# A change to a kernel

A Trainium2 kernel in Tile for eight cores. Each change is traced through the code before it is run; then its result is given, and at the end why.

## The inputs

From the reference program:

~~~python
kernel_name = 'mk_decoder_postln_d1_seqx_r4_678064'
~~~

The reference program's inputs, by name, type and shape, before any split over the cores:

~~~text
x: bfloat16 [16, 100, 512]
ctx_2048: bfloat16 [16, 361, 512]
mask_1xSxS2_ff0: bfloat16 [1, 100, 361]
L0_attn_w_q: bfloat16 [512, 512]
L0_attn_w_k: bfloat16 [512, 512]
L0_attn_w_v: bfloat16 [512, 512]
L0_attn_w_o: bfloat16 [512, 512]
L0_xattn_Wq: bfloat16 [512, 2048]
L0_xattn_bq: bfloat16 [2048]
L0_xattn_Wk: bfloat16 [512, 512]
L0_xattn_bk: bfloat16 [512]
L0_xattn_Wv: bfloat16 [512, 512]
L0_xattn_bv: bfloat16 [512]
L0_xattn_Wo: bfloat16 [2048, 512]
L0_xattn_qn_w: bfloat16 [128]
L0_xattn_kn_w: bfloat16 [128]
L0_ffn_router_w: bfloat16 [512, 8]
L0_ffn_router_b: bfloat16 [8]
L0_ffn_expert_w: bfloat16 [8, 512, 512]
L0_ffn_expert_b: bfloat16 [8, 512]
L0_ffn_proj_w: bfloat16 [512, 512]
L0_ffn_proj_b: bfloat16 [512]
L0_ffn_norm_w: bfloat16 [512]
~~~

## The kernel

This version passes the check below.

~~~python
import concourse.tile as tile
from concourse import mybir
F32 = mybir.dt.float32
BF = mybir.dt.bfloat16
ACT = mybir.ActivationFunctionType
OP = mybir.AluOpType
AX = mybir.AxisListType
S = 100
E = 361
D = 512
NH = 16
NB = 2
T = NB * S
ETILES = [(0, 121), (121, 120), (241, 120)]
def input_shard_spec():
    ax = ("core_a", "core_b", "hbm")
    return {"x": (ax, None, None), "ctx_2048": (ax, None, None)}
def kernel(tc, ins, outs):
    nc = tc.nc
    out = outs[0]
    with nc.allow_low_precision(reason="bf16 matmul operands"), \
            tc.sbuf_pool(name="const", bufs=1) as cp, \
            tc.sbuf_pool(name="wts", bufs=1) as wp, \
            tc.sbuf_pool(name="act", bufs=1) as ap, \
            tc.sbuf_pool(name="work", bufs=2) as wk, \
            tc.psum_pool(name="ps", bufs=2) as ps:
        def pmm(shape=(128, 512), dt=F32):
            return ps.tile(list(shape), dt, tag="mm", name="pmm")
        def psc(shape, dt=F32):
            return ps.tile(list(shape), dt, tag="sc", name="psc")
        def ppt(shape, dt=F32):
            return ps.tile(list(shape), dt, tag="pt", name="ppt")
        def pac(shape, dt=F32):
            return ps.tile(list(shape), dt, tag="ac", name="pac")
        x_sb = ap.tile([S, NB, D], BF, name="x_sb")
        nc.sync.dma_start(out=x_sb[:], in_=ins["x"].rearrange("b s d -> s b d"))
        wT = {}
        for n in ("w_q", "w_k", "w_v"):
            t = wp.tile([128, 4, D], BF, name=n + "T", tag=n[0:3] + "T")
            nc.sync.dma_start_transpose(out=t[:], in_=ins["L0_attn_" + n][:, :])
            wT[n] = t
        ctx_sb = ap.tile([121, NB, 3, D], BF, name="ctx_sb")
        for b in range(NB):
            for j, (e0, en) in enumerate(ETILES):
                nc.sync.dma_start(out=ctx_sb[:en, b, j, :], in_=ins["ctx_2048"][b, e0:e0 + en, :])
        wk_sb = wp.tile([128, 4, D], BF, name="wk_sb", tag="wk_sb")
        nc.sync.dma_start(out=wk_sb[:], in_=ins["L0_xattn_Wk"].rearrange("(c p) n -> p c n", p=128))
        wv_sb = wp.tile([128, 4, D], BF, name="wv_sb", tag="wv_sb")
        nc.sync.dma_start(out=wv_sb[:], in_=ins["L0_xattn_Wv"].rearrange("(c p) n -> p c n", p=128))
        t = wp.tile([128, 4, D], BF, name="w_oT", tag="w_oT")
        nc.sync.dma_start_transpose(out=t[:], in_=ins["L0_attn_w_o"][:, :])
        wT["w_o"] = t
        prm = cp.tile([64, 128], BF, name="prm")
        nc.gpsimd.memset(prm[:], 0.0)
        rows = 0
        prow = {}
        for n, r in (("L0_xattn_bq", 16), ("L0_xattn_bk", 4), ("L0_xattn_bv", 4), ("L0_xattn_qn_w", 1), ("L0_xattn_kn_w", 1)):
            nc.gpsimd.dma_start(out=prm[rows:rows + r, :], in_=ins[n].rearrange("(r p) -> r p", p=128))
            prow[n] = rows
            rows += r
        nc.gpsimd.dma_start(out=prm[rows:rows + 32, :], in_=ins["L0_ffn_expert_b"].rearrange("e (r p) -> (e r) p", p=128))
        prow["expert_b"] = rows
        mask_bf = cp.tile([S, E], BF, name="mask_bf")
        nc.gpsimd.dma_start(out=mask_bf[:], in_=ins["mask_1xSxS2_ff0"][0, :, :])
        rw_bf = cp.tile([128, 4, 8], BF, name="rw_bf")
        nc.gpsimd.dma_start(out=rw_bf[:], in_=ins["L0_ffn_router_w"].rearrange("(c p) e -> p c e", p=128))
        rb_bf = cp.tile([1, 8], BF, name="rb_bf")
        nc.gpsimd.dma_start(out=rb_bf[:], in_=ins["L0_ffn_router_b"][:].unsqueeze(0))
        pb_bf = cp.tile([1, D], BF, name="pb_bf")
        nc.gpsimd.dma_start(out=pb_bf[:], in_=ins["L0_ffn_proj_b"][:].unsqueeze(0))
        nw_bf = cp.tile([S, D], BF, name="nw_bf")
        nc.gpsimd.dma_start(out=nw_bf[:], in_=ins["L0_ffn_norm_w"][:].partition_broadcast(S))
        wq_sb = wp.tile([128, 4, 2048], BF, name="wq_sb", tag="wq_sb")
        for c in range(4):
            nc.sync.dma_start(out=wq_sb[:, c, :], in_=ins["L0_xattn_Wq"][c * 128:(c + 1) * 128, :])
        wo_sb = wp.tile([128, 16, D], BF, name="wo_sb")
        wo_v = ins["L0_xattn_Wo"].rearrange("(c p) n -> p c n", p=128)
        for c in range(4):
            nc.sync.dma_start(out=wo_sb[:, 4 * c:4 * c + 4, :], in_=wo_v[:, 4 * c:4 * c + 4, :])
        ew_sb = []
        for e in range(8):
            t = wp.tile([128, 4, D], BF, name=f"ew{e}", tag=("ew0", "ew1", "w_qT", "w_kT", "w_vT", "wk_sb", "wv_sb", "w_oT")[e])
            nc.sync.dma_start(out=t[:], in_=ins["L0_ffn_expert_w"][e].rearrange("(c p) n -> p c n", p=128))
            ew_sb.append(t)
        pw_sb = wp.tile([128, 4, D], BF, name="pw_sb")
        nc.sync.dma_start(out=pw_sb[:], in_=ins["L0_ffn_proj_w"].rearrange("(c p) n -> p c n", p=128))
        idf = cp.tile([128, 128], F32, name="idf")
        nc.gpsimd.memset(idf[:], 0.0)
        nc.gpsimd.affine_select(out=idf[:], in_=idf[:], compare_op=OP.not_equal, fill=1.0, base=0,
                                pattern=[[-1, 128]], channel_multiplier=1)
        idb = cp.tile([128, 128], BF, name="idb")
        nc.vector.tensor_copy(idb[:], idf[:])
        caus = cp.tile([S, 4, S], BF, name="caus")
        nc.gpsimd.memset(caus[:], 0.0)
        nc.gpsimd.affine_select(out=caus[:], in_=caus[:], compare_op=OP.is_ge, fill=-1e30, base=0,
                                pattern=[[0, 4], [-1, S]], channel_multiplier=1)
        onesd = cp.tile([128, 128], BF, name="onesd")
        nc.vector.memset(onesd[:], 1.0 / 128.0)
        ones = cp.tile([1, 128], BF, name="ones")
        nc.vector.memset(ones[:], 1.0)
        eps6 = cp.tile([128, 1], F32, name="eps6")
        nc.vector.memset(eps6[:], 1e-6)
        eps5 = cp.tile([128, 1], F32, name="eps5")
        nc.vector.memset(eps5[:], 1e-5)
        rw_f = cp.tile([128, 4, 8], F32, name="rw_f")
        nc.vector.tensor_copy(rw_f[:], rw_bf[:])
        pp = ppt([128, 64], BF)
        nc.tensor.transpose(pp[:], prm[:], idb[:64, :64])
        prmT = cp.tile([128, 64], F32, name="prmT")
        nc.vector.tensor_copy(prmT[:], pp[:])
        bq = prmT[:, prow["L0_xattn_bq"]:prow["L0_xattn_bq"] + 16]
        bk = prmT[:, prow["L0_xattn_bk"]:prow["L0_xattn_bk"] + 4]
        bv = prmT[:, prow["L0_xattn_bv"]:prow["L0_xattn_bv"] + 4]
        eb = prmT[:, prow["expert_b"]:prow["expert_b"] + 32]
        gqk = cp.tile([128, 1], F32, name="gqk")
        nc.vector.scalar_tensor_tensor(out=gqk[:], in0=prmT[:, 24:25], scalar=float(128 ** -0.5),
                                       in1=prmT[:, 25:26], op0=OP.mult, op1=OP.mult)
        flip = [0]
        def evac(o, i):
            flip[0] ^= 1
            if flip[0]:
                nc.vector.tensor_copy(o, i)
            else:
                nc.scalar.copy(o, i)
        xT = ap.tile([128, 4, T], BF, name="xT")
        for b in range(NB):
            p = ppt([128, 4, S], BF)
            for c in range(4):
                nc.tensor.transpose(p[:, c, :], x_sb[:, b, c * 128:(c + 1) * 128], idb[:S, :S])
            evac(xT[:, :, b * S:(b + 1) * S], p[:])
        qT = ap.tile([128, 4, T], BF, name="qT")
        kT = ap.tile([128, 4, T], BF, name="kT")
        for dst, w in ((qT, wT["w_q"]), (kT, wT["w_k"])):
            for m2 in range(2):
                p = pmm((128, 2, T))
                for m1 in range(2):
                    m = 2 * m2 + m1
                    for c in range(4):
                        nc.tensor.matmul(p[:, m1, :], w[:, c, m * 128:(m + 1) * 128], xT[:, c, :],
                                         start=(c == 0), stop=(c == 3))
                if dst is qT:
                    nc.scalar.mul(dst[:, 2 * m2:2 * m2 + 2, :], p[:], float(32 ** -0.5))
                else:
                    nc.vector.tensor_copy(dst[:, 2 * m2:2 * m2 + 2, :], p[:])
        va = ap.tile([S, NB, NH, 33], BF, name="va")
        nc.gpsimd.memset(va[:], 1.0)
        for b in range(NB):
            p = pmm((S, NH, 32))
            for c in range(4):
                nc.tensor.matmul(p[:].rearrange("s h d -> s (h d)"), xT[:, c, b * S:(b + 1) * S], wT["w_v"][:, c, :],
                                 start=(c == 0), stop=(c == 3))
            evac(va[:, b, :, 0:32], p[:])
        cT = ap.tile([128, 4, NB, E], BF, name="cT")
        for b in range(NB):
            for j, (e0, en) in enumerate(ETILES):
                p = ppt([128, 4, 122], BF)
                for c in range(4):
                    nc.tensor.transpose(p[:, c, :en], ctx_sb[:en, b, j, c * 128:(c + 1) * 128], idb[:en, :en])
                evac(cT[:, :, b, e0:e0 + en], p[:, :, :en])
        oT = ap.tile([128, 4, T], BF, name="oT")
        x1 = []
        x1T = ap.tile([128, 4, T], BF, name="x1T")
        def layernorm_stats(r, eps):
            st = wk.tile([S, 6], F32, name="st")
            nc.vector.bn_stats(st[:], r)
            mv = wk.tile([S, 2], F32, name="mv")
            nc.vector.bn_aggr(mv[:], st[:])
            l = wk.tile([S, 1], F32, name="lnv")
            nc.scalar.activation(l[:], mv[:, 1:2], ACT.Ln, bias=eps[:S, :])
            rs = wk.tile([S, 1], F32, name="rsd")
            nc.scalar.activation(rs[:], l[:], ACT.Exp, scale=-0.5)
            return mv, rs
        for b in range(NB):
            bs = slice(b * S, (b + 1) * S)
            po = [pac([S, 8, 33]) for _ in range(2)]
            for g in range(4):
                p = psc([S, 4, S])
                nc.tensor.matmul(p[:].rearrange("q h k -> q (h k)"), idb[:S, :S], caus[:].rearrange("q h k -> q (h k)"),
                                 start=True, stop=False, skip_group_check=True)
                rp = slice(32 * g, 32 * g + 32)
                for c in range(4):
                    nc.tensor.matmul(p[:, c, :], qT[rp, c, bs], kT[rp, c, bs], start=False, stop=(c == 3),
                                     skip_group_check=True)
                mx = wk.tile([S, 4], F32, name="mx")
                nc.vector.tensor_reduce(mx[:], p[:], axis=AX.X, op=OP.max)
                t = wk.tile([S, 4, S], BF, name="tsub")
                nc.vector.tensor_tensor(t[:], p[:], mx[:].unsqueeze(2).to_broadcast([S, 4, S]), op=OP.subtract)
                pe = wk.tile([S, 4, S], BF, name="pexp")
                nc.scalar.activation(pe[:], t[:], ACT.Exp)
                pt = ppt([S, 4, S], BF)
                for c in range(4):
                    nc.tensor.transpose(pt[:, c, :], pe[:, c, :], idb[:S, :S])
                pts = wk.tile([S, 4, S], BF, name="pts")
                evac(pts[:], pt[:])
                for c in range(4):
                    h = 4 * c + g
                    nc.tensor.matmul(po[h // 8][:, h % 8, :], pts[:, c, :], va[:, b, h, :], start=True, stop=True,
                                     skip_group_check=True)
            o_sb = wk.tile([S, NH, 32], BF, name="o_sb")
            for hf in range(2):
                rs = wk.tile([S, 8, 1], F32, name="rs8")
                nc.vector.reciprocal(rs[:], po[hf][:, :, 32:33])
                nc.vector.tensor_tensor(o_sb[:, 8 * hf:8 * hf + 8, :], po[hf][:, :, 0:32],
                                        rs[:].to_broadcast([S, 8, 32]), op=OP.mult)
            p = ppt([128, 4, S], BF)
            for c in range(4):
                nc.tensor.transpose(p[:, c, :], o_sb[:].rearrange("s h d -> s (h d)")[:, c * 128:(c + 1) * 128], idb[:S, :S])
            evac(oT[:, :, bs], p[:])
            p = pmm((S, D))
            for c in range(4):
                nc.tensor.matmul(p[:], oT[:, c, bs], wT["w_o"][:, c, :], start=(c == 0), stop=(c == 3))
            r = wk.tile([S, D], F32, name="r")
            nc.vector.tensor_tensor(r[:], p[:], x_sb[:, b, :], op=OP.add)
            mv, rs = layernorm_stats(r[:], eps5)
            xb = wk.tile([S, D], BF, name="xb")
            nc.vector.tensor_scalar(xb[:], r[:], mv[:, 0:1], rs[:], op0=OP.subtract, op1=OP.mult)
            xf = ap.tile([S, D], F32, name=f"x1f{b}")
            nc.gpsimd.tensor_scalar(xf[:], r[:], mv[:, 0:1], rs[:], op0=OP.subtract, op1=OP.mult)
            x1.append(xf)
            p = ppt([128, 4, S], BF)
            for c in range(4):
                nc.tensor.transpose(p[:, c, :], xb[:, c * 128:(c + 1) * 128], idb[:S, :S])
            evac(x1T[:, :, bs], p[:])
        kxT = ap.tile([128, 4, NB, E], BF, name="kxT")
        v_sb = ap.tile([121, NB, 3, D], BF, name="v_sb")
        for b in range(NB):
            for g in range(4):
                p = pmm((128, E))
                for c in range(4):
                    nc.tensor.matmul(p[:], wk_sb[:, c, g * 128:(g + 1) * 128], cT[:, c, b, :], start=(c == 0), stop=(c == 3))
                kr = wk.tile([128, E], BF, name="kr")
                nc.vector.tensor_scalar(kr[:], p[:], bk[:, g:g + 1], None, op0=OP.add)
                sq = wk.tile([128, E], BF, name="ksq")
                nc.scalar.activation(sq[:], p[:], ACT.Square, bias=bk[:, g:g + 1])
                p2 = pmm((128, E))
                nc.tensor.matmul(p2[:], onesd[:], sq[:], start=True, stop=True)
                ln = wk.tile([128, E], F32, name="kln")
                nc.scalar.activation(ln[:], p2[:], ACT.Ln, bias=eps6[:])
                rk = wk.tile([128, E], BF, name="krs")
                nc.scalar.activation(rk[:], ln[:], ACT.Exp, scale=-0.5)
                nc.vector.tensor_tensor(kxT[:, g, b, :], kr[:], rk[:], op=OP.mult)
            for j, (e0, en) in enumerate(ETILES):
                p = pmm((121, D))
                for c in range(4):
                    nc.tensor.matmul(p[:en, :], cT[:, c, b, e0:e0 + en], wv_sb[:, c, :], start=(c == 0), stop=(c == 3))
                evac(v_sb[:en, b, j, :], p[:en, :])
        qxT = ap.tile([128, NH, T], BF, name="qxT")
        for h2 in range(8):
            p = pmm((128, 2, T))
            for hh in range(2):
                h = 2 * h2 + hh
                for c in range(4):
                    nc.tensor.matmul(p[:, hh, :], wq_sb[:, c, h * 128:(h + 1) * 128], x1T[:, c, :], start=(c == 0), stop=(c == 3))
            qr = wk.tile([128, 2, T], BF, name="qr")
            sq = wk.tile([128, 2, T], BF, name="qsq")
            for hh in range(2):
                h = 2 * h2 + hh
                nc.vector.tensor_scalar(qr[:, hh, :], p[:, hh, :], bq[:, h:h + 1], gqk[:], op0=OP.add, op1=OP.mult)
                nc.scalar.activation(sq[:, hh, :], p[:, hh, :], ACT.Square, bias=bq[:, h:h + 1])
            p2 = pmm((128, 2, T))
            nc.tensor.matmul(p2[:].rearrange("p a t -> p (a t)"), onesd[:], sq[:].rearrange("p a t -> p (a t)"), start=True, stop=True)
            ln = wk.tile([128, 2, T], F32, name="qln")
            nc.scalar.activation(ln[:], p2[:], ACT.Ln, bias=eps6[:])
            rq = wk.tile([128, 2, T], BF, name="qrs")
            nc.scalar.activation(rq[:], ln[:], ACT.Exp, scale=-0.5)
            nc.vector.tensor_tensor(qxT[:, 2 * h2:2 * h2 + 2, :], qr[:], rq[:], op=OP.mult)
        oxT = ap.tile([128, NH, T], BF, name="oxT")
        x2 = []
        x2T = ap.tile([128, 4, T], BF, name="x2T")
        wbc = ap.tile([128, 8, T], BF, name="wbc")
        for b in range(NB):
            bs = slice(b * S, (b + 1) * S)
            for g in range(4):
                P4 = []
                sm = wk.tile([S, 4], F32, name="sm")
                for hh in range(4):
                    h = 4 * g + hh
                    p = psc([S, E])
                    nc.tensor.matmul(p[:], qxT[:, h, bs], kxT[:, g, b, :], start=True, stop=True)
                    tt = wk.tile([S, E], F32, name="tt")
                    nm = wk.tile([S, 1], F32, name="nm")
                    nc.vector.tensor_tensor_reduce(tt[:], p[:], mask_bf[:], scale=-1.0, scalar=3e38, op0=OP.add,
                                                   op1=OP.min, accum_out=nm[:])
                    pe = wk.tile([S, E], BF, name="pe", bufs=8)
                    nc.scalar.activation(pe[:], tt[:], ACT.Exp, bias=nm[:], scale=-1.0, accum_out=sm[:, hh:hh + 1])
                    P4.append(pe)
                rs = wk.tile([S, 4], F32, name="rs4")
                nc.vector.reciprocal(rs[:], sm[:])
                dg = wk.tile([S, 4, S], BF, name="dg")
                for hh in range(4):
                    nc.vector.tensor_scalar(dg[:, hh, :], idb[:S, :S], rs[:, hh:hh + 1], None, op0=OP.mult)
                po = pac([128, 4 * S])
                for j, (e0, en) in enumerate(ETILES):
                    pt = ppt([121, 4, S])
                    for hh in range(4):
                        nc.tensor.matmul(pt[:en, hh, :], P4[hh][:, e0:e0 + en], dg[:, hh, :], start=True, stop=True,
                                         skip_group_check=True)
                    pts = wk.tile([121, 4, S], BF, name="ptx")
                    evac(pts[:en], pt[:en])
                    nc.tensor.matmul(po[:], v_sb[:en, b, j, g * 128:(g + 1) * 128], pts[:en].rearrange("e h q -> e (h q)"),
                                     start=(j == 0), stop=(j == 2))
                nc.scalar.activation(oxT[:, 4 * g:4 * g + 4, bs], po[:].rearrange("p (h q) -> p h q", h=4), ACT.Identity,
                                     bias=bv[:, g:g + 1])
            p = pmm((S, D))
            for h in range(NH):
                nc.tensor.matmul(p[:], oxT[:, h, bs], wo_sb[:, h, :], start=(h == 0), stop=(h == NH - 1))
            r = wk.tile([S, D], F32, name="r")
            nc.vector.tensor_tensor(r[:], p[:], x1[b][:], op=OP.add)
            mv, rs = layernorm_stats(r[:], eps5)
            xf = ap.tile([S, D], F32, name=f"x2f{b}")
            nc.vector.tensor_scalar(xf[:], r[:], mv[:, 0:1], rs[:], op0=OP.subtract, op1=OP.mult)
            x2.append(xf)
            p = ppt([128, 4, S], F32)
            for c in range(4):
                nc.tensor.transpose(p[:, c, :], xf[:, c * 128:(c + 1) * 128], idf[:S, :S])
            nc.vector.tensor_copy(x2T[:, :, bs], p[:])
            x2Tf = wk.tile([128, 4, S], F32, name="x2Tf")
            nc.scalar.copy(x2Tf[:], p[:])
            pl = ppt([S, 8])
            for c in range(4):
                nc.tensor.matmul(pl[:], x2Tf[:, c, :], rw_f[:, c, :], start=(c == 0), stop=False)
            nc.tensor.matmul(pl[:], ones[:, :S], rb_bf[:], start=False, stop=True)
            lg = wk.tile([S, 8], F32, name="lg")
            nc.vector.tensor_copy(lg[:], pl[:])
            m8 = wk.tile([S, 8], F32, name="m8")
            nc.vector.max(m8[:], lg[:])
            nm = wk.tile([S, 1], F32, name="nm1")
            nc.vector.tensor_scalar(nm[:], m8[:, 0:1], -1.0, None, op0=OP.mult)
            ex = wk.tile([S, 8], F32, name="ex")
            nc.scalar.activation(ex[:], lg[:], ACT.Exp, bias=nm[:])
            sel = wk.tile([S, 8], F32, name="sel")
            ss = wk.tile([S, 1], F32, name="ss")
            nc.vector.scalar_tensor_tensor(out=sel[:], in0=lg[:], scalar=m8[:, 1:2], in1=ex[:], op0=OP.is_ge, op1=OP.mult,
                                           accum_out=ss[:])
            rr = wk.tile([S, 1], F32, name="rr")
            nc.vector.reciprocal(rr[:], ss[:])
            wb = wk.tile([S, 8], F32, name="wb")
            nc.vector.tensor_scalar(wb[:], sel[:], rr[:], None, op0=OP.mult)
            wx = wk.tile([S, 8, 128], BF, name="wx")
            nc.vector.tensor_copy(wx[:], wb[:].unsqueeze(2).to_broadcast([S, 8, 128]))
            for hf in range(2):
                p = ppt([128, 4, S])
                for e in range(4):
                    nc.tensor.matmul(p[:, e, :], wx[:, 4 * hf + e, :], idb[:S, :S], start=True, stop=True, skip_group_check=True)
                evac(wbc[:, 4 * hf:4 * hf + 4, bs], p[:])
        pcs = [pac([128, 2, T]) for _ in range(2)]
        for e in range(8):
            hs = wk.tile([128, 4, T], BF, name="hs")
            for f2 in range(2):
                p = pmm((128, 2, T))
                for f1 in range(2):
                    f = 2 * f2 + f1
                    for c in range(4):
                        nc.tensor.matmul(p[:, f1, :], ew_sb[e][:, c, f * 128:(f + 1) * 128], x2T[:, c, :], start=(c == 0), stop=(c == 3))
                for f1 in range(2):
                    f = 2 * f2 + f1
                    nc.scalar.activation(hs[:, f, :], p[:, f1, :], ACT.Silu, bias=eb[:, 4 * e + f:4 * e + f + 1])
            gs = wk.tile([128, 4, T], BF, name="gs")
            nc.vector.tensor_tensor(gs[:], hs[:], wbc[:, e, :].unsqueeze(1).to_broadcast([128, 4, T]), op=OP.mult)
            for f2 in range(2):
                nc.tensor.matmul(pcs[f2][:].rearrange("p a t -> p (a t)"), idb[:],
                                 gs[:, 2 * f2:2 * f2 + 2, :].rearrange("p a t -> p (a t)"), start=(e == 0), stop=(e == 7))
        cmT = ap.tile([128, 4, T], BF, name="cmT")
        for f2 in range(2):
            evac(cmT[:, 2 * f2:2 * f2 + 2, :], pcs[f2][:])
        fin = ap.tile([128, NB, D], BF, name="fin")
        nc.gpsimd.memset(fin[:], 0.0)
        every = wp.tile([128, 8, NB * D], BF, name="every", tag="wq_sb")
        for b in range(NB):
            bs = slice(b * S, (b + 1) * S)
            p = pmm((S, D))
            for c in range(4):
                nc.tensor.matmul(p[:], cmT[:, c, bs], pw_sb[:, c, :], start=(c == 0), stop=False)
            nc.tensor.matmul(p[:], ones[:, :S], pb_bf[:], start=False, stop=True)
            y = wk.tile([S, D], F32, name="r")
            nc.vector.tensor_tensor(y[:], p[:], x2[b][:], op=OP.add)
            sq = wk.tile([S, D], F32, name="ysq")
            ss = wk.tile([S, 1], F32, name="yss")
            nc.scalar.activation(sq[:], y[:], ACT.Square, accum_out=ss[:])
            l = wk.tile([S, 1], F32, name="lnv")
            nc.scalar.activation(l[:], ss[:], ACT.Ln, bias=eps6[:S, :], scale=1.0 / D)
            rs = wk.tile([S, 1], F32, name="rsd")
            nc.scalar.activation(rs[:], l[:], ACT.Exp, scale=-0.5)
            z = wk.tile([S, D], F32, name="z")
            nc.vector.scalar_tensor_tensor(out=z[:], in0=y[:], scalar=rs[:], in1=nw_bf[:], op0=OP.mult, op1=OP.mult)
            z2 = wk.tile([S, D], F32, name="z2")
            nc.vector.tensor_tensor(z2[:], z[:], x2[b][:], op=OP.add)
            mv, rs = layernorm_stats(z2[:], eps5)
            nc.vector.tensor_scalar(fin[:S, b, :], z2[:], mv[:, 0:1], rs[:], op0=OP.subtract, op1=OP.mult)
        with tc.collective(replica_groups=[list(range(8))], shared_outs=[every[:]], sems=1) as cc:
            (recv,) = cc.sems
            cc.remote_dma_broadcast_einops(every[:], fin[:].rearrange("p b d -> p (b d)"), remote_sem=recv, repeat="R p f -> S p R f")
            cc.wait_inc(recv, 16, acquire=[every[:]])
        nc.sync.dma_start(out=out.rearrange("(r b) s d -> s r b d", b=NB),
                          in_=every[:S].rearrange("s r (b d) -> s r b d", b=NB))
~~~

## The check

Each version is built for the chip and then run in the instruction-level simulator with its race detector on. The run must end, and the outputs must be finite and agree with the reference within bounds. A version can fail by a data race, a semaphore race, a deadlock, NaN or inf, wrong values, a read of memory that it has not written, or a refusal by the build. The simulator fills memory that was never written with NaN and refuses most reads of bytes that still belong to an earlier tile. Tile gives a tile its slot at its first write; tiles of one tag take their slots in the order in which the code first writes them, while other ready work may be reordered; a deadlock over slots is found when the kernel is built.

## Change 1, to the kernel above

~~~diff
--- before.py
+++ after.py
@@ -1,5 +1,7 @@
+from contextlib import ExitStack
 import concourse.tile as tile
 from concourse import mybir
+from concourse.libnrt import PhysicalAddress, get_dma_mask_from_physical, logical_to_physical_core_id
 F32 = mybir.dt.float32
 BF = mybir.dt.bfloat16
 ACT = mybir.ActivationFunctionType
@@ -15,6 +17,15 @@
 def input_shard_spec():
     ax = ("core_a", "core_b", "hbm")
     return {"x": (ax, None, None), "ctx_2048": (ax, None, None)}
+def _routes(arm):
+    rank = arm.logical % 8
+    base = arm.logical - rank
+    node = arm.node_id_4
+    def pa(r):
+        return PhysicalAddress.from_phys(logical_to_physical_core_id(base + r, node), node_id=node)
+    dst = pa(0)
+    masks = [get_dma_mask_from_physical(pa(r).phys, dst.phys) for r in range(8)]
+    return rank, dst.pnc, dst.rid, masks[rank], sum(bin(m).count("1") for m in masks[1:])
 def kernel(tc, ins, outs):
     nc = tc.nc
     out = outs[0]
@@ -23,7 +34,8 @@
             tc.sbuf_pool(name="wts", bufs=1) as wp, \
             tc.sbuf_pool(name="act", bufs=1) as ap, \
             tc.sbuf_pool(name="work", bufs=2) as wk, \
-            tc.psum_pool(name="ps", bufs=2) as ps:
+            tc.psum_pool(name="ps", bufs=2) as ps, \
+            ExitStack() as es:
         def pmm(shape=(128, 512), dt=F32):
             return ps.tile(list(shape), dt, tag="mm", name="pmm")
         def psc(shape, dt=F32):
@@ -32,6 +44,7 @@
             return ps.tile(list(shape), dt, tag="pt", name="ppt")
         def pac(shape, dt=F32):
             return ps.tile(list(shape), dt, tag="ac", name="pac")
+        nc.scalar.preload_act_table_set("natural_log_exp_and_others")
         x_sb = ap.tile([S, NB, D], BF, name="x_sb")
         nc.sync.dma_start(out=x_sb[:], in_=ins["x"].rearrange("b s d -> s b d"))
         wT = {}
@@ -363,9 +376,10 @@
         cmT = ap.tile([128, 4, T], BF, name="cmT")
         for f2 in range(2):
             evac(cmT[:, 2 * f2:2 * f2 + 2, :], pcs[f2][:])
-        fin = ap.tile([128, NB, D], BF, name="fin")
-        nc.gpsimd.memset(fin[:], 0.0)
-        every = wp.tile([128, 8, NB * D], BF, name="every", tag="wq_sb")
+        fin = ap.tile([S, NB, D], BF, name="fin")
+        every = wp.tile([S, 7, NB, D], BF, name="every", tag="wq_sb")
+        cc = es.enter_context(tc.collective(replica_groups=[list(range(8))], shared_outs=[every[:]], sems=NB))
+        outv = out.rearrange("(r b) s d -> b s r d", b=NB)
         for b in range(NB):
             bs = slice(b * S, (b + 1) * S)
             p = pmm((S, D))
@@ -387,9 +401,14 @@
             nc.vector.tensor_tensor(z2[:], z[:], x2[b][:], op=OP.add)
             mv, rs = layernorm_stats(z2[:], eps5)
             nc.vector.tensor_scalar(fin[:S, b, :], z2[:], mv[:, 0:1], rs[:], op0=OP.subtract, op1=OP.mult)
-        with tc.collective(replica_groups=[list(range(8))], shared_outs=[every[:]], sems=1) as cc:
-            (recv,) = cc.sems
-            cc.remote_dma_broadcast_einops(every[:], fin[:].rearrange("p b d -> p (b d)"), remote_sem=recv, repeat="R p f -> S p R f")
-            cc.wait_inc(recv, 16, acquire=[every[:]])
-        nc.sync.dma_start(out=out.rearrange("(r b) s d -> s r b d", b=NB),
-                          in_=every[:S].rearrange("s r (b d) -> s r b d", b=NB))
+            for arm in tc.SwitchCoreId([mybir.EngineType.Pool, mybir.EngineType.SP], n=128):
+                rank, pid, rid, mask, total = _routes(arm)
+                if rank == 0:
+                    if b == 0:
+                        cc.wait_entry_barrier(synchronizes=[])
+                    nc.sync.dma_start(out=outv[b, :, 0, :], in_=fin[:, b, :])
+                    cc.wait_inc(cc.sems[b], total, acquire=[every[:, :, b, :]])
+                    nc.sync.dma_start(out=outv[b, :, 1:8, :], in_=every[:, :, b, :])
+                else:
+                    cc.remote_dma(every[:, rank - 1, b, :], fin[:, b, :], remote_sem=cc.sems[b], local_sem=None,
+                                  pid=pid, routing_id=rid, dma_engine_mask=mask)
~~~

### Trace

1. The hunks in order.
 - Imports: `ExitStack`, and three names from `concourse.libnrt`.
 - `_routes(arm)`: host arithmetic giving rank, pid, routing id, DMA mask and a total.
 - The `with` header: `ExitStack() as es` is added last, after the pools.
 - `preload_act_table_set("natural_log_exp_and_others")` on ScalarE at the start.
 - `fin` becomes [100, 2, 512]; its memset goes; `every` becomes [100, 7, 2, 512] in tag `wq_sb`; the collective is opened before the last loop with `sems=NB`; `outv` is a view of `out`.
 - The single broadcast, the wait for 16 and the final store go. Per `b`, a switch over core ids replaces them: rank 0 stores and waits, ranks 1 to 7 send.

2. Space. Old `every` was 8 × 1024 × 2 = 16384 bytes per partition. The new one is 7 × 2 × 512 × 2 = 14336. The other tile of the tag, `wq_sb`, is 4 × 2048 × 2 = 16384, so the slot keeps its size. `fin` keeps 2048 bytes per partition. Nothing grows, and PSUM tags are untouched.

3. Does anything read the part of `fin` that the memset used to fill? The old broadcast read all 128 partitions, hence the memset. Now `fin[:, b, :]` has 100 partitions, and `nc.vector.tensor_scalar(fin[:S, b, :], ...)` writes exactly those 100 × 512 elements before the switch of the same trip. For b=0 the readers take only slice 0, for b=1 only slice 1. No unwritten byte is read.

4. Shapes of the stores. `out` has 16 batches of [100, 512]. `outv` is "b s r d" = [2, 100, 8, 512], with batch index 2r + b.
 - Rank 0: `outv[b, :, 0, :]` is [100, 512] and matches `fin[:, b, :]`.
 - The others: `outv[b, :, 1:8, :]` is [100, 7, 512] and `every[:, :, b, :]` is [100, 7, 512].
 - Rank 1 writes slot 0, which goes to r=1 (batches 2 and 3). Rank 4 writes slot 3, to r=4 (batches 8 and 9). Rank 7 writes slot 6, to r=7 (14 and 15).
 The old store had `(r b)` with the sender in the R position, so the order is unchanged. All indices stay in bounds.

5. Who writes `every` before rank 0 reads it? For b=0, seven senders each execute `cc.remote_dma(every[:, rank - 1, b, :], fin[:, b, :], ...)`, covering slots 0 to 6 fully. Rank 0's read follows `cc.wait_inc(cc.sems[b], total, acquire=[every[:, :, b, :]])`, and the acquire names the same bytes as the store. The store is on SP while the wait may sit on Pool; the acquired tile is what Tile's dependency tracking joins. Both engines are listed in `SwitchCoreId`. No read precedes its data if the count is right.

6. Is the count right? `total` sums the popcounts of `masks[1:]`, the masks of ranks 1 to 7 toward rank 0. Each sender passes `masks[rank]` from the same function for the same destination, so sender and receiver compute from one table. The old code waited for 16 over eight senders, two increments per sender. If each engine in the mask posts one increment, two per mask gives 14, and `total` follows whatever the masks are. The Trainium skill's DMA page says participating engines each post a +1 after their data. It says also that plain SWDGE posts from all 16 whatever the shape; how a masked remote DMA counts is not stated there. The old 16 from eight sources shows only that the old broadcast did not post 16 per sender.

7. Could one wait be met by the wrong increments? The DMA page warns about two in-flight DMAs sharing a semaphore when the wait is partial. Here `cc.sems[0]` serves b=0 only and `cc.sems[1]` serves b=1 only. Each sender contributes once to each, and the wait takes the full sum. Early completions from one sender cannot stand in for another's, and b=1 cannot fill b=0's count.

8. Does b=1's traffic collide with b=0's store? A sender may finish b=1 while rank 0 is still storing `every[:, :, 0, :]`. The send writes `every[:, rank - 1, 1, :]`. Per slot the two ranges are bytes 0–1023 and 1024–2047, which are disjoint. `fin` slice 1 is likewise written by VectorE while slice 0 is being sent; those bytes are disjoint too. This closes.

9. Can a remote write land while rank 0's PE still reads `wq_sb`? `every` reuses that slot. The last reads of `wq_sb` are in the `qxT` loop, long before in program order. `shared_outs=[every[:]]` declares the tile to the collective, whose entry barrier exists to tell peers that it is free. Rank 0 issues no remote DMA, so it consumes the barrier explicitly with `cc.wait_entry_barrier(synchronizes=[])`, once, at b=0. The senders have no printed wait; the old broadcast had none either, although it also wrote into a reused slot. Whether `remote_dma` waits for the barrier as the broadcast does lies in the builder and is left out. The empty `synchronizes` suits rank 0, which writes nothing remote. No printed line shows an unordered write.

10. Deadlock? Rank 0 waits on seven senders; the senders wait on nothing from rank 0 except the entry barrier, which precedes its `wait_inc`. The ready signals are given at the collective's opening, before the loop. For b=1 only `wait_inc` remains on rank 0, and the senders reach it without waiting for rank 0's stores. No cycle forms. On context order, `es` is last in the header and so exits before the pools, closing the collective while `every` still has its slot.

11. `local_sem=None`: is `fin` overwritten before the send has read it? Each slice is written once, `fin` is alone in its tag with bufs=1, and nothing later uses it. Rank 0's count proves that the data was taken. This closes without a local wait.

12. Crossbar transposes beside remote writes: the hang page warns of this pairing. The four `dma_start_transpose` calls load q, k, v and o weights, which feed results that must exist before any rank's `fin`. A fast sender could still be ahead of rank 0, but rank 0's `every` slot frees only after its `qxT` loop, which depends on x1T and so on all four transposes. The barrier orders this as well.

13. The table preload. Exp and Ln share the named set by the ScalarE page, so it is a real set. Silu later needs another; the page says that a load is placed before every activation needing one. An early load changes no values.

14. Who writes `out` on ranks 1 to 7? Previously every rank stored all 16 batches; now only the rank-0 arm stores. If the check read each core's own `out`, seven would be unwritten. The check speaks of the outputs agreeing with the reference and does not print which core's copy is read. Rank 0's copy is complete, with all 16 batches stored. This is the largest open point, and no printed line turns it into a failure.

15. Weighing. Shapes, bytes, counts and ordering close on printed lines. The riskiest new access is rank 0's read of `every[:, :, b, :]`, closed by `cc.wait_inc(cc.sems[b], total, acquire=[every[:, :, b, :]])` with one semaphore per `b`. Residual risks are the unwritten `out` on other ranks, first, and the senders' unseen barrier wait, second. The forecast is that the version passes.

Verdict before the run: it passes the check (chance of passing: 68 in 100).

### Result

The version passed the check.

## Why change 1 passed

A near version read memory that it had not written, or went out of bounds:

~~~text
concourse.bass_interp.WorkerFailure: Worker process crashed during simulation: 6 (exit code 1), 7 (exit code 1)
Worker 6 raised RuntimeError: Attempt to read data for sbuf tensor every_1785 (id: 364) accessed memory that's potentially conflicting with
- wq_sb_149 (line 86, id: 20)
(The other workers' errors are in this exception's `raised`, and on stderr.)
~~~

From that version to this one:

~~~diff
--- before.py
+++ after.py
@@ -402,13 +402,13 @@
             mv, rs = layernorm_stats(z2[:], eps5)
             nc.vector.tensor_scalar(fin[:S, b, :], z2[:], mv[:, 0:1], rs[:], op0=OP.subtract, op1=OP.mult)
-            for arm in tc.SwitchCoreId([mybir.EngineType.Pool], n=128):
+            for arm in tc.SwitchCoreId([mybir.EngineType.Pool, mybir.EngineType.SP], n=128):
                 rank, pid, rid, mask, total = _routes(arm)
                 if rank == 0:
                     if b == 0:
                         cc.wait_entry_barrier(synchronizes=[])
+                    nc.sync.dma_start(out=outv[b, :, 0, :], in_=fin[:, b, :])
                     cc.wait_inc(cc.sems[b], total, acquire=[every[:, :, b, :]])
+                    nc.sync.dma_start(out=outv[b, :, 1:8, :], in_=every[:, :, b, :])
                 else:
                     cc.remote_dma(every[:, rank - 1, b, :], fin[:, b, :], remote_sem=cc.sems[b], local_sem=None,
                                   pid=pid, routing_id=rid, dma_engine_mask=mask)
-            nc.sync.dma_start(out=outv[b, :, 0, :], in_=fin[:, b, :])
-            nc.sync.dma_start(out=outv[b, :, 1:8, :], in_=every[:, :, b, :])
~~~

The riskiest place is the store of `every[:, :, b, :]`. On rank 0 those bytes are written only by the seven peers' `cc.remote_dma(every[:, rank - 1, b, :], ...)`. On ranks 1 to 7 nothing writes their own `every` at all, so its slot in tag `wq_sb` still holds the tile `wq_sb`.

Two things keep it right. The store stands in the `rank == 0` arm, so no other core reads its own `every`. Within that arm it follows `cc.wait_inc(cc.sems[b], total, acquire=[every[:, :, b, :]])`. That call by itself holds no engine; it makes this core's later accesses to the acquired bytes wait for the count, and a dependent inside the arm waits for that arm's `total`. SP is in the switch because the stores issue there.

The near version had both stores after the switch, so every core ran them. Workers 6 and 7 crashed, and worker 6's message names a read of `every_1785` conflicting with `wq_sb_149`: a sender reading a slot that still belonged to the earlier tile. The rule is the check's refusal to read bytes of an earlier tile, shown by the message; the store's placement comes from the code.

On a chip. No chip run of this version is shown, and a pass in the simulator leaves that open.

The trace in hindsight. Step 5, with step 4's full coverage of slots 0 to 6, decided it for rank 0, but no step says that on ranks 1 to 7 `every` is never written, the fault the near version met; step 14 notes only that those ranks do not store. Step 10's "Rank 0 waits on seven senders" is loose: `wait_inc` itself holds no engine; the later access to `every` waits for the count. Step 5's "the wait may sit on Pool" is false for the same reason: called as it is here, without `block_collective=True`, `wait_inc` executes nothing on Pool, and the SP store itself waits for the count. Steps 6, 9, 10 and 12 lean on unprinted builder behaviour (increments per mask bit, barrier signalling). The pass settles the count and step 14's doubt about `out` for this check. 14336, 16384 and the batch indices recount correctly.

To carry over. When a broadcast to all cores becomes a gather to one, and nothing else writes the senders' own copies of the receive buffer, as here, check that every read of it sits in the receiver's arm, after a wait that acquires it.
